# A change to a kernel

A Trainium2 kernel in raw Bass. Each change is traced through the code before it is run; then its result is given, and at the end why.

## The inputs

From the reference program:

~~~python
kernel_name = 'mk_sandwich_d2_jaxref_r8_80c9d9'
~~~

The reference program's inputs, by name, type and shape:

~~~text
L0_attn_x: float32 [4, 1024, 128]
L0_attn_w_q: float32 [128, 1024]
L0_attn_w_k: float32 [128, 1024]
L0_attn_w_v: float32 [128, 1024]
L0_attn_w_u: float32 [1024, 128]
L0_attn_b_u: float32 [128]
L0_ffn_gate_w: float32 [128, 8]
L0_ffn_gate_b: float32 [8]
L0_ffn_rw1: float32 [8, 128, 256]
L0_ffn_rb1: float32 [8, 256]
L0_ffn_rw2: float32 [8, 128, 256]
L0_ffn_rb2: float32 [8, 256]
L0_ffn_rw3: float32 [8, 256, 128]
L0_ffn_rb3: float32 [8, 128]
L0_ffn_sw1: float32 [2, 128, 256]
L0_ffn_sb1: float32 [2, 256]
L0_ffn_sw2: float32 [2, 128, 256]
L0_ffn_sb2: float32 [2, 256]
L0_ffn_sw3: float32 [2, 256, 128]
L0_ffn_sb3: float32 [2, 128]
L1_attn_norm1_w: float32 [128]
L1_attn_norm2_w: float32 [128]
L1_attn_g_wq: float32 [128, 128]
L1_attn_g_kv_down: float32 [128, 32]
L1_attn_g_k_up: float32 [32, 32]
L1_attn_g_v_up: float32 [32, 32]
L1_attn_g_wo: float32 [128, 128]
L1_attn_l_wq: float32 [128, 128]
L1_attn_l_wk: float32 [128, 32]
L1_attn_l_wv: float32 [128, 32]
L1_attn_l_wo: float32 [128, 128]
L1_ffn_norm_gamma: float32 [128]
L1_ffn_slot_norm_gamma: float32 [128]
L1_ffn_slot_embeds: float32 [8, 64, 128]
L1_ffn_w1: float32 [8, 128, 512]
L1_ffn_b1: float32 [8, 512]
L1_ffn_w2: float32 [8, 512, 128]
L1_ffn_b2: float32 [8, 128]
~~~

## The kernel

This version passes the check below. Parts that the changes do not touch are left out, as marked.

~~~python
import numpy as np
import concourse.bass as bass
from concourse import mybir
from contextlib import ExitStack
F32 = mybir.dt.float32
F32R = mybir.dt.float32r
BF16 = mybir.dt.bfloat16
U32 = mybir.dt.uint32
ALU = mybir.AluOpType
ACT = mybir.ActivationFunctionType
AX = mybir.AxisListType
ds = bass.ds
P = 128
BATCH, SEQ, D = 4, 1024, 128
NB = SEQ // P
NBLK = BATCH * NB
HALF = 512
LN_EPS = 1e-5
class Chain:
    def __init__(self, eng, sem, base=0):
        self.eng, self.sem, self.base, self.n = eng, sem, base, 0
    def did(self, ins):
        ins.then_inc(self.sem, 1)
        self.n += 1
    def settle(self):
        self.eng.wait_ge(self.sem, self.base + self.n)
def split_passes(hi_lo_a, hi_lo_b):
    (ah, al), (bh, bl) = hi_lo_a, hi_lo_b
    return [(ah, bh), (ah, bl), (al, bh)]
NORM_STEPS = 2 * NB + 5
def layernorm_parts(dve, chain, x_of, out_of, t, count):
    def statistics(blks):
        for blk in blks:
            chain.did(dve.bn_stats(t.stats[:, blk, :], x_of(blk)))
    def variance():
        chain.settle()
        mean_e, sq_e, mean_o, sq_o = (t.stats[:, :, c] for c in (1, 2, 4, 5))
        chain.did(dve.scalar_tensor_tensor(t.square[:], sq_e, D * LN_EPS, sq_o, ALU.add, ALU.add))
        chain.did(dve.tensor_tensor(t.gap[:], mean_e, mean_o, ALU.subtract))
        chain.did(dve.tensor_tensor(t.twice[:], mean_e, mean_o, ALU.add))
        chain.settle()
        chain.did(dve.scalar_tensor_tensor(t.gap[:], t.gap[:], 0.25, t.gap[:], ALU.mult, ALU.mult))
        chain.did(dve.tensor_scalar(t.mean[:], t.twice[:], 0.5, None, ALU.mult))
        chain.settle()
        dve.scalar_tensor_tensor(t.var[:], t.square[:], 1.0 / D, t.gap[:], ALU.mult, ALU.add).then_inc(t.var_ready, 1)
    def normalize(blks):
        dve.wait_ge(t.rstd_ready, count + 1)
        for blk in blks:
            chain.did(dve.tensor_scalar(out_of(blk), x_of(blk), t.mean[:, blk:blk + 1], t.rstd[:, blk:blk + 1],
                                        ALU.subtract, ALU.mult))
    quarters = [range(blk, blk + 2) for blk in range(0, NB, 2)]
    return [*(lambda q=q: statistics(q) for q in quarters), variance,
            *(lambda q=q: normalize(q) for q in (range(0, 4), range(4, NB))), chain.settle]
def layernorm(*args):
    for part in layernorm_parts(*args):
        part()
def inverse_root(pool, t, minus_half, count):
    pool.wait_ge(t.var_ready, count + 1)
    pool.tensor_tensor(t.rstd[:], t.var[:], minus_half, ALU.pow).then_inc(t.rstd_ready, 1)
class NormTiles:
    def __init__(self, ctx, nc, name):
        sb = lambda n, shape: ctx.enter_context(nc.sbuf_tensor(f"{name}_{n}", shape, F32))
        sem = lambda n: ctx.enter_context(nc.semaphore(f"{name}_{n}"))
        self.stats = sb("stats", [P, NB, 6])
        self.square, self.gap, self.twice, self.mean, self.var, self.rstd = (
            sb(n, [P, NB]) for n in ("square", "gap", "twice", "mean", "var", "rstd"))
        self.var_ready, self.rstd_ready, self.chain = sem("var_ready"), sem("rstd_ready"), sem("chain")
A_HEADS, A_HD = 16, 64
PAIRS = A_HEADS // 2
ALL_PAIRS = BATCH * PAIRS
HALVES = 2 * BATCH
KEYS_SCALE = 1.0 / A_HD
A_UNITS = [[(0, 0, 0, 512)], [(1, 0, 128, 384)], [(2, 0, 256, 256), (3, 256, 384, 128)],
           *([(j, 0, 0, 512)] for j in range(5)), [(5, 0, 128, 384)], [(6, 0, 256, 256), (7, 256, 384, 128)]]
UNITS_A_PAIR = len(A_UNITS)
FIRST_OF_CHUNK, LAST_OF_CHUNK = (0, 3), (2, 9)
chunk_of = lambda u: 0 if u < 3 else 1
width_of = lambda u: sum(w for _, _, _, w in A_UNITS[u])
diagonals = lambda u: [off for j, off, _, _ in A_UNITS[u] if j // 4 == chunk_of(u)]
CUTS_UP_TO = [sum(len(diagonals(v)) for v in range(u + 1)) for u in range(UNITS_A_PAIR)]
ADDS_UP_TO = [sum(len(A_UNITS[v]) for v in range(u + 1) if v not in FIRST_OF_CHUNK) for u in range(UNITS_A_PAIR)]
CUTS, ADDS = CUTS_UP_TO[-1], ADDS_UP_TO[-1]
IN_RING = [u for u in range(UNITS_A_PAIR) if u not in FIRST_OF_CHUNK]
RING = 4
MAX_UNITS = [[(0, 0, 0, 128), (1, 128, 0, 256)], [(2, 0, 0, 384)], [(3, 0, 0, 512)], [(4, 0, 0, 512)],
             [(5, 0, 0, 512)], [(4, 0, 512, 128), (5, 128, 512, 256)], [(6, 0, 0, 512)], [(6, 0, 512, 384)],
# ... lines 87 to 102 stand in the diff
    return [(half, n % 4 * 2 + s // 5)]
def outputs_of_slot(n, s):
    blocks = {7: (0,), 8: (1,), 9: (2, 3)}
    return [(n // PAIRS - 1, t) for t in blocks.get(s, ())] if n >= PAIRS and n % PAIRS == 0 else []
def inputs_of_slot(n, s):
    return [(n // PAIRS + 1, s // 9)] if n % PAIRS == 3 and n // PAIRS + 1 < BATCH and s in (7, 9) else []
def maxima_of_slot(n, table, s):
    if s not in table:
        return []
    ahead, k = table[s]
    return [(n + ahead, k)] if 0 <= n + ahead < ALL_PAIRS else []
def attention_layer0(nc, g):
    with ExitStack() as ctx:
        def sb(name, shape, dt=F32):
            return ctx.enter_context(nc.sbuf_tensor("a_" + name, shape, dt))
        def pb(name, shape):
            return ctx.enter_context(nc.psum_tensor("a_" + name, shape, F32))
        def sem(name):
            sems.append(nc.alloc_semaphore(name="a_" + name))
            return sems[-1]
        sems = []
        w_hl = sb("w_hl", [P, 6, D * 8], F32R)
        w_u = sb("w_u", [P, PAIRS, D])
        b_u = sb("b_u", [P, D])
        x_norm = sb("x_norm", [P, NB, D])
        y = x_norm
        xT_hi = [sb(f"xT_hi{i}", [P, SEQ], F32R) for i in range(2)]
        xT_lo = [sb(f"xT_lo{i}", [P, SEQ], F32R) for i in range(2)]
        q_hi = [sb(f"q_hi{i}", [P, SEQ], F32R) for i in range(2)]
        q_lo = [sb(f"q_lo{i}", [P, SEQ], F32R) for i in range(2)]
        k_hi = [sb(f"k_hi{i}", [P, SEQ], F32R) for i in range(2)]
        k_lo = [sb(f"k_lo{i}", [P, SEQ], F32R) for i in range(2)]
        v_half = [sb(f"v{i}", [P, NB, HALF]) for i in range(2)]
        first = [sb(f"first{c}", [P, 2, HALF]) for c in range(2)]
        ring = [sb(f"ring{i}", [P, 2, HALF]) for i in range(RING)]
        outT = sb("outT", [P, OUT_SLOTS, SEQ])
        row_inv = [sb(f"row_inv{c}", [P, HALF]) for c in range(2)]
        largest = sb("largest", [P, NB, 2])
        part_max = sb("part_max", [P, NB, 2])
        masked = [sb(f"masked{i}", [P, 2, (256, HALF)[i]], BF16) for i in range(2)]
        spread = sb("spread", [P, 4, P], F32R)
        shift = [sb(f"shift{c}", [P, HALF], F32R) for c in range(2)]
        minus_one = sb("minus_one", [P, P], F32R)
        ident_r = sb("ident_r", [P, P], F32R)
        ones = sb("ones", [P, A_HD])
        norm = NormTiles(ctx, nc, "a_norm")
        st_ps = [pb(f"st{i}", [P, 2, HALF]) for i in range(2)]
        mx_ps = pb("mx", [P, 2, HALF])
        o_ps = pb("o_ps", [P, HALF])
        p_ps = pb("p_ps", [P, HALF])
        raw = outT
        first_x_loaded, x_loaded = sem("first_x_loaded"), sem("x_loaded")
        loaded, split_hi, split_lo = sem("loaded"), sem("split_hi"), sem("split_lo")
        zeroed = sem("zeroed")
        xT_done, xT_hi_done, xT_lo_done = sem("xT_done"), sem("xT_hi_done"), sem("xT_lo_done")
        qk_done, qk_hi_done, qk_lo_done = sem("qk_done"), sem("qk_hi_done"), sem("qk_lo_done")
        v_done, v_kept = sem("v_done"), sem("v_kept")
        scored, exp_done, cut, added = sem("scored"), sem("exp_done"), sem("cut"), sem("added")
        maxed, max_read, max_ready = sem("maxed"), sem("max_read"), sem("max_ready")
        turned, shift_kept = sem("turned"), sem("shift_kept")
        pv_done, o_kept = sem("pv_done"), sem("o_kept")
        summed, sums_kept = sem("summed"), sem("sums_kept")
        inv_ready, out_kept = sem("inv_ready"), sem("out_kept")
        y_done, y_kept = sem("y_done"), sem("y_kept")
        rows_of = lambda h: slice(h * A_HD, (h + 1) * A_HD)
        def probs_of(n, u):
            if u in FIRST_OF_CHUNK:
                return first[chunk_of(u)]
            return ring[(n * len(IN_RING) + IN_RING.index(u)) % RING]
        with nc.Block() as block:
            @block.sync
            def _(sp):
                def fetch(batches, signal):
                    src = g.inputs["L0_attn_x"][batches[0]:batches[-1] + 1].rearrange("b (t p) n -> p (b t) n", p=P)
                    sp.dma_start(g.x[:, batches[0] * NB:(batches[-1] + 1) * NB, :], src).then_inc(signal, 16)
                fetch([0], first_x_loaded)
                for n, w in enumerate((g.inputs["L0_attn_w_q"], g.inputs["L0_attn_w_k"], g.inputs["L0_attn_w_v"])):
                    sp.dma_start(raw[:, n, :], w).then_inc(loaded, 16)
                fetch(range(1, BATCH), x_loaded)
                sp.dma_start(w_u[:], g.inputs["L0_attn_w_u"].rearrange("(t p) n -> p t n", p=P)).then_inc(x_loaded, 16)
                sp.dma_start(b_u[:], g.inputs["L0_attn_b_u"].partition_broadcast(P)).then_inc(x_loaded, 16)
            @block.scalar
            def _(act):
                act.activation(ident_r[:], g.ident[:], ACT.Copy)
                act.wait_ge(loaded, 3 * 16)
                for n in range(3):
                    act.activation(w_hl[:, 2 * n, :], raw[:, n, :], ACT.Copy).then_inc(split_hi, 1)
            @block.gpsimd
            def _(pool):
                pool.memset(spread[:].bitcast(F32), 0.0)
                pool.memset(ones[:], 1.0)
                pool.memset(minus_one[:].bitcast(F32), 0.0).then_inc(zeroed, 1)
                pool.wait_ge(zeroed, 1)
                for h in range(2):
                    pool.memset(minus_one[h * A_HD:h * A_HD + 1, :].bitcast(F32), -1.0).then_inc(zeroed, 1)
                    pool.wait_ge(zeroed, 2 + h)
                inverse_root(pool, norm, g.minus_half[:, 0:NB], 0)
            @block.vector
            def _(dve):
                dve.wait_ge(first_x_loaded, 16)
                layernorm(dve, Chain(dve, norm.chain), lambda blk: g.x[:, blk, :], lambda blk: x_norm[:, blk, :], norm, 0)
                for n in range(3):
                    dve.wait_ge(split_hi, n + 1)
                    dve.tensor_tensor(w_hl[:, 2 * n + 1, :], raw[:, n, :],
                                      w_hl[:, 2 * n, :].bitcast(F32), ALU.subtract).then_inc(split_lo, 1)
                dve.wait_ge(split_lo, 3)
        with nc.Block() as block:
            @block.gpsimd
            def _(pool):
                def cut_diagonals(n, u):
                    for i, off in enumerate(diagonals(u)):
                        block_on_diagonal = probs_of(n, u)[:, :, off:off + P]
                        pool.wait_ge(exp_done, n * UNITS_A_PAIR + u + 1)
                        pool.affine_select(block_on_diagonal, block_on_diagonal, pattern=[[0, 2], [1, P]],
                                           compare_op=ALU.is_ge, fill=0.0, base=0, channel_multiplier=-1).then_inc(cut, 1)
                def add_up(n, u):
                    c = chunk_of(u)
                    total = first[c]
                    before = n * ADDS + ADDS_UP_TO[u] - len(A_UNITS[u])
                    for i, (_, off, q, w) in enumerate(A_UNITS[u]):
                        pool.wait_ge(exp_done, n * UNITS_A_PAIR + u + 1)
                        pool.wait_ge(pv_done, n * UNITS_A_PAIR + FIRST_OF_CHUNK[c] + 1)
                        pool.wait_ge(cut, n * CUTS + CUTS_UP_TO[u])
                        if before + i:
                            pool.wait_ge(added, before + i)
                        pool.tensor_tensor(total[:, :, q:q + w], total[:, :, q:q + w], probs_of(n, u)[:, :, off:off + w],
                                           ALU.add).then_inc(added, 1)
                def scale_output(n, c):
                    out = outT[:, n % OUT_SLOTS, c * HALF:(c + 1) * HALF]
                    pool.wait_ge(o_kept, 2 * n + c + 1)
                    pool.wait_ge(inv_ready, 4 * (2 * n + c + 1))
                    pool.tensor_tensor(out, out, row_inv[c][:], ALU.mult).then_inc(out_kept, 1)
                normed = 1
                for n in range(ALL_PAIRS):
                    for u in range(UNITS_A_PAIR):
                        if n and u == 4:
                            scale_output(n - 1, 0)
                        if n and u == 7:
                            scale_output(n - 1, 1)
# ... lines 242 to 248 stand in the diff
                    scale_output(ALL_PAIRS - 1, c)
                inverse_root(pool, norm, g.minus_half[:, 0:NB], normed)
                assert normed == 2 * BATCH - 1
            @block.tensor
            def _(pe):
                shared = [None]
                def take_shared(user, count):
                    if shared[0]:
                        pe.wait_ge(*shared[0])
                    shared[0] = (user, count)
                def project(m, k):
                    b, half, qk = m // PAIRS, k // 2, 1 - k % 2
                    take_shared(qk_lo_done, 4 * m + k + 1)
                    if m % PAIRS == 0:
                        pe.wait_ge(xT_lo_done, 2 * b + 2)
                    cols = slice(half * HALF, (half + 1) * HALF)
                    w_hi, w_lo = (w_hl[:, 2 * qk + part, m % PAIRS * P:(m % PAIRS + 1) * P] for part in range(2))
                    todo = split_passes((w_hi, w_lo), (xT_hi[b % 2][:, cols], xT_lo[b % 2][:, cols]))
                    for i, (a, r) in enumerate(todo):
                        last = pe.matmul(p_ps[:], a, r, start=i == 0, stop=i == len(todo) - 1)
                    last.then_inc(qk_done, 1)
                def project_values(half, blk):
                    b = half // 2
                    take_shared(v_kept, NB * half + blk + 1)
                    pe.wait_ge(xT_lo_done, 2 * b + 2)
                    toks, cols = slice(blk * P, (blk + 1) * P), slice(half % 2 * HALF, (half % 2 + 1) * HALF)
                    todo = split_passes((xT_hi[b % 2][:, toks], xT_lo[b % 2][:, toks]), (w_hl[:, 4, cols], w_hl[:, 5, cols]))
                    for i, (a, r) in enumerate(todo):
                        last = pe.matmul(p_ps[:], a, r, start=i == 0, stop=i == len(todo) - 1)
                    last.then_inc(v_done, 1)
                def turn_input(b, c):
                    take_shared(xT_lo_done, 2 * b + c + 1)
                    pe.wait_ge(norm.chain, XN_CHAIN[b])
                    for t in range(4):
                        last = pe.transpose(p_ps[:, t * P:(t + 1) * P], x_norm[:, c * 4 + t, :], g.ident[:])
                    last.then_inc(xT_done, 1)
                def output(b, t):
                    take_shared(y_kept, 4 * b + t + 1)
                    pe.wait_ge(out_kept, 2 * PAIRS * (b + 1))
                    for i in range(2):
                        blk = 2 * t + i
                        for p in range(PAIRS):
                            last = pe.matmul(p_ps[:, i * P:(i + 1) * P],
                                             outT[:, (b * PAIRS + p) % OUT_SLOTS, blk * P:(blk + 1) * P], w_u[:, p, :],
                                             start=p == 0, stop=p == PAIRS - 1)
                    last.then_inc(y_done, 1)
                def add_rows(n, c):
                    pe.wait_ge(max_read, min(MAXES * (n + 2 if c else n + 1) + (0 if c else 3), MAXES * ALL_PAIRS))
                    pe.wait_ge(added, n * ADDS + ADDS_UP_TO[LAST_OF_CHUNK[c]])
                    for h in range(2):
                        last = pe.matmul(mx_ps[rows_of(h), 1, :], ones[:], first[c][:, h, :], start=True, stop=True)
                    last.then_inc(summed, 1)
                def maxima(m, k):
                    if m or k:
                        pe.wait_ge(max_read, m * MAXES + k)
                    if k == 0:
                        pe.wait_ge(qk_hi_done, 4 * m + 2)
                        if m:
                            pe.wait_ge(shift_kept, 2 * m)
                        if m > 1:
                            pe.wait_ge(sums_kept, 2 * (m - 1))
                    if k == 3:
                        pe.wait_ge(qk_hi_done, 4 * m + 4)
                        pe.wait_ge(shift_kept, 2 * m + 1)
                        if m:
                            pe.wait_ge(sums_kept, 2 * m - 1)
                    for i, off, key, w in MAX_UNITS[k]:
                        for h in range(2):
                            last = pe.matmul(mx_ps[:, h, off:off + w], q_hi[m % 2][rows_of(h), i * P:(i + 1) * P],
                                             k_hi[m % 2][rows_of(h), key:key + w], start=True, stop=True)
                    last.then_inc(maxed, 1)
                def turn_maxima(m, c):
                    pe.wait_ge(max_ready, 2 * m + c + 1)
                    for t in range(4):
                        last = pe.matmul(mx_ps[:, 0, t * P:(t + 1) * P], spread[:, t, :], ident_r[:],
                                         start=True, stop=True)
                    last.then_inc(turned, 1)
                def score(n, u):
                    c = chunk_of(u)
                    if n * UNITS_A_PAIR + u >= 2:
# ... lines 329 to 364 left out
                for n in range(-1, ALL_PAIRS + 1):
                    running, m = 0 <= n < ALL_PAIRS, n + 1
                    for s in range(UNITS_A_PAIR):
                        if running:
                            score(n, s)
                        for of, k in maxima_of_slot(n, MAXES_EARLY, s):
                            maxima(of, k)
                        if running and s > 0:
# ... lines 373 to 377 left out
                        if running and s == 2:
                            turn_maxima(n, 1)
                        if running and s == 5:
                            add_rows(n, 0)
                        if m < ALL_PAIRS and s == 5:
                            turn_maxima(m, 0)
                        if m < ALL_PAIRS and s in PROJECTIONS:
# ... lines 385 to 391 left out
                        for of, k in maxima_of_slot(n, MAXES_LATE, s):
                            maxima(of, k)
            @block.scalar
            def _(act):
# ... lines 396 to 408 left out
                    act.activation(shift[c][:], mx_ps[:, 0, :], ACT.Copy).then_inc(shift_kept, 1)
                def keep_output(n, c):
                    act.wait_ge(pv_done, n * UNITS_A_PAIR + LAST_OF_CHUNK[c] + 1)
                    act.activation(outT[:, n % OUT_SLOTS, c * HALF:(c + 1) * HALF], o_ps[:], ACT.Copy).then_inc(o_kept, 1)
                def keep_sums(n, c):
                    act.wait_ge(summed, 2 * n + c + 1)
                    if n:
                        act.wait_ge(out_kept, 2 * (n - 1) + c + 1)
                    act.activation(row_inv[c][:], mx_ps[:, 1, :], ACT.Copy).then_inc(sums_kept, 1)
                def exponentials(n, u):
                    act.wait_ge(scored, n * UNITS_A_PAIR + u + 1)
                    if u in FIRST_OF_CHUNK:
                        if n:
                            act.wait_ge(summed, 2 * (n - 1) + chunk_of(u) + 1)
                    elif n * len(IN_RING) + IN_RING.index(u) >= RING:
                        was_n, was_i = divmod(n * len(IN_RING) + IN_RING.index(u) - RING, len(IN_RING))
                        act.wait_ge(pv_done, was_n * UNITS_A_PAIR + IN_RING[was_i] + 1)
                        act.wait_ge(added, was_n * ADDS + ADDS_UP_TO[IN_RING[was_i]])
                    w = width_of(u)
                    act.activation(probs_of(n, u)[:, :, 0:w], st_ps[u % 2][:, :, 0:w], ACT.Exp).then_inc(exp_done, 1)
                for c in range(2):
                    keep_input(0, c)
                for n in range(-1, ALL_PAIRS + 1):
                    running, m = 0 <= n < ALL_PAIRS, n + 1
                    for s in range(UNITS_A_PAIR):
                        if running:
                            exponentials(n, s)
                        if n > 0 and s == 0:
                            keep_output(n - 1, 1)
                        if running and s == 3:
                            keep_output(n, 0)
                        if n > 0 and s == 2:
                            keep_sums(n - 1, 1)
                        if running and s == 2:
                            keep_shift(n, 1)
                        if running and s == 5:
                            keep_sums(n, 0)
                        if m < ALL_PAIRS and s == 5:
                            keep_shift(m, 0)
                        if m < ALL_PAIRS and s in PROJECTIONS:
                            keep_projection(m, PROJECTIONS[s])
                        for half, blk in values_of_slot(n, s):
                            keep_values(half, blk)
                        for b, c in inputs_of_slot(n, s):
                            keep_input(b, c)
            @block.vector
            def _(dve):
                def low_projection(m, k):
                    half, qk = k // 2, 1 - k % 2
                    cols = slice(half * HALF, (half + 1) * HALF)
                    dve.wait_ge(qk_hi_done, 4 * m + k + 1)
                    if qk:
                        ins = dve.scalar_tensor_tensor(k_lo[m % 2][:, cols], p_ps[:], KEYS_SCALE,
                                                       k_hi[m % 2][:, cols].bitcast(F32), ALU.mult, ALU.subtract)
                    else:
                        ins = dve.tensor_tensor(q_lo[m % 2][:, cols], p_ps[:], q_hi[m % 2][:, cols].bitcast(F32),
                                                ALU.subtract)
                    ins.then_inc(qk_lo_done, 1)
                def low_input(b, c):
                    cols = slice(c * HALF, (c + 1) * HALF)
                    dve.wait_ge(xT_hi_done, 2 * b + c + 1)
                    dve.tensor_tensor(xT_lo[b % 2][:, cols], p_ps[:], xT_hi[b % 2][:, cols].bitcast(F32),
                                      ALU.subtract).then_inc(xT_lo_done, 1)
                def read_maxima(m, k):
                    dve.wait_ge(maxed, m * MAXES + k + 1)
                    if k in PARTIAL:
                        i = MAX_UNITS[k][0][0]
                        last = dve.tensor_reduce(part_max[:, i, :], mx_ps[:], AX.X, ALU.max)
                    else:
                        for part, (i, off, key, w) in enumerate(reversed(MAX_UNITS[k])):
                            if i >= 4:
                                dve.wait_ge(max_read, m * MAXES + {4: 4, 5: 5, 6: 7, 7: 9}[i])
                            for h in range(2):
                                so_far = part_max[:, i, h:h + 1] if i >= 4 else -3e38
                                last = dve.tensor_tensor_reduce(masked[1 - part][:, h, 0:w], mx_ps[:, h, off:off + w],
                                                                g.mask_wide[:, HALF - w:HALF], 1.0, so_far, ALU.add,
                                                                ALU.max, largest[:, i, h:h + 1])
                    last.then_inc(max_read, 1)
                def spread_maxima(m, c):
                    dve.wait_ge(max_read, m * MAXES + (3 if c == 0 else MAXES))
# ... lines 489 to 495 stand in the diff
                    dve.reciprocal(row_inv[c][:, cols], row_inv[c][:, cols]).then_inc(inv_ready, 1)
                def add_bias(b, t):
                    dve.wait_ge(y_done, 4 * b + t + 1)
                    dve.tensor_tensor(y[:, 2 * t:2 * t + 2, :], p_ps[:, 0:2 * P].rearrange("p (t n) -> p t n", t=2),
                                      b_u[:].unsqueeze(1).to_broadcast([P, 2, D]), ALU.add).then_inc(y_kept, 1)
                chain = Chain(dve, norm.chain, NORM_STEPS)
                def normalized(b, count):
                    dve.wait_ge(x_loaded, 3 * 16)
                    return layernorm_parts(dve, chain, lambda blk: g.x[:, b * NB + blk, :],
                                           lambda blk: x_norm[:, blk, :], norm, count)
                def finished(b, count):
                    y_of = lambda blk: y[:, blk, :]
                    x_all = g.x[:, b * NB:(b + 1) * NB, :]
                    def residual():
                        chain.settle()
# ... lines 511 to 517 stand in the diff
                        return normalized(n // PAIRS + 1, count)
# ... lines 519 to 545 stand in the diff
                                invert_sums(n - back, c, quarter)
                        for piece in pieces[PIECES_BEFORE[s]:PIECES_BEFORE[s + 1] if s < 9 else len(pieces)]:
                            piece()
                for part in finished(BATCH - 1, 2 * BATCH - 1):
                    part()
        nc.clear_and_free_semaphores(sems)
        nc.all_engine_barrier()
E_ROUTED, E_SHARED = 8, 2
EXPERTS = E_ROUTED + E_SHARED
HID = 256
HB = HID // P
CHUNKS = NBLK * P // HALF
TOP = 8
def mixture_layer0(nc, g):
    with ExitStack() as ctx:
        def sb(name, shape, dt=F32):
            return ctx.enter_context(nc.sbuf_tensor("m_" + name, shape, dt))
        def sem(name):
            return ctx.enter_context(nc.semaphore("m_" + name))
        w12 = sb("w12", [P, EXPERTS, 2, HID])
        w3 = sb("w3", [P, EXPERTS, HB, D])
        w_hl = [sb(f"w_hl{i}", [P, 2, 2, HID], F32R) for i in range(2)]
        b12 = sb("b12", [P, 2, EXPERTS, HB])
        b3 = sb("b3", [EXPERTS, D])
        gate_hl = sb("gate_hl", [P, 2, E_ROUTED], F32R)
        gate_w = sb("gate_w", [P, E_ROUTED])
        gate_b = sb("gate_b", [E_ROUTED, 1])
        iota = sb("iota", [P, E_ROUTED])
        x_norm = sb("x_norm", [P, NB, D])
        xT_hi = sb("xT_hi", [P, NBLK * P], F32R)
        xT_lo = sb("xT_lo", [P, NBLK * P], F32R)
        acc = sb("acc", [P, NBLK, D])
        gates = sb("gates", [P, NBLK, EXPERTS])
        norm = NormTiles(ctx, nc, "m_norm")
        loaded, prepared = sem("loaded"), sem("prepared")
        lg_kept, small_loaded = sem("lg_kept"), sem("small_loaded")
        xT_done, xT_hi_done, xT_lo_done = sem("xT_done"), sem("xT_hi_done"), sem("xT_lo_done")
        lg_done, lgT_kept, turned, gexp_ready, gexp_done = (sem(n) for n in (
            "lg_done", "lgT_kept", "turned", "gexp_ready", "gexp_done"))
        gates_turned, gatesT_kept, b3_done, b3_kept = (sem(n) for n in (
            "gates_turned", "gatesT_kept", "b3_done", "b3_kept"))
        w_free, w_hi_done, w_split = sem("w_free"), sem("w_hi_done"), sem("w_split")
        up_done, silu_done, glu_done = sem("up_done"), sem("silu_done"), sem("glu_done")
        down_done, weighed, added = sem("down_done"), sem("weighed"), sem("added")
        with ExitStack() as pctx:
            def psb(name, shape, dt=F32):
                return pctx.enter_context(nc.sbuf_tensor("m_" + name, shape, dt))
            lgT = psb("lgT", [E_ROUTED, SEQ])
            lg = psb("lg", [P, NBLK, E_ROUTED])
            top = psb("top", [P, NBLK, TOP])
            idx = psb("idx", [P, NBLK, TOP], U32)
            idx_f = psb("idx_f", [P, NBLK, 2])
            diff = psb("diff", [P, NBLK, E_ROUTED + 1])
            g_exp = psb("g_exp", [P, NBLK, E_ROUTED + 1])
            g_sum = psb("g_sum", [P, NBLK])
            weight = psb("weight", [P, NBLK, 2])
            hot = [psb(f"hot{i}", [P, NBLK, E_ROUTED]) for i in range(2)]
            gatesT = [psb(f"gatesT{i}", [EXPERTS, SEQ]) for i in range(2)]
            tr = [pctx.enter_context(nc.psum_tensor(f"m_tr{i}", [P, HALF], F32)) for i in range(2)]
            lg_ps = pctx.enter_context(nc.psum_tensor("m_lg_ps", [EXPERTS, SEQ], F32))
            lgt_ps = pctx.enter_context(nc.psum_tensor("m_lgt_ps", [P, HALF], F32))
            gt_ps = [pctx.enter_context(nc.psum_tensor("m_gt_ps", [EXPERTS, SEQ], F32)), lg_ps]
            NORMS = BATCH * NORM_STEPS
            GATES = 2 * NBLK + 10
            with nc.Block() as block:
                @block.sync
                def _(sp):
                    small = ((gate_w[:], g.inputs["L0_ffn_gate_w"]),
                             (gate_b[:], g.inputs["L0_ffn_gate_b"].rearrange("(e a) -> e a", a=1)),
                             (iota[:], g.inputs["c_iota"].partition_broadcast(P)),
                             (b3[0:E_ROUTED, :], g.inputs["L0_ffn_rb3"]), (b3[E_ROUTED:EXPERTS, :], g.inputs["L0_ffn_sb3"]))
                    for out, src in small:
                        sp.dma_start(out, src).then_inc(small_loaded, 16)
                    with nc.allow_non_contiguous_dma(reason="biases, one value per partition"):
                        for e0, n, letter in ((0, E_ROUTED, "r"), (E_ROUTED, E_SHARED, "s")):
                            for j in range(2):
                                src = g.inputs[f"L0_ffn_{letter}b{j + 1}"].rearrange("e (h p) -> p (e h)", p=P)
                                sp.dma_start(b12[:, j, e0:e0 + n, :].rearrange("p e h -> p (e h)"),
                                             src).then_inc(loaded, 16)
                                sp.dma_start(w12[:, e0:e0 + n, j, :], g.inputs[f"L0_ffn_{letter}w{j + 1}"]
# ... lines 626 to 690 left out
                def _(dve):
# ... lines 692 to 707 left out
                    largest = top[:, :, 0:1]
                    chain.did(dve.tensor_tensor(diff[:, :, 0:E_ROUTED], lg[:],
                                                largest.to_broadcast([P, NBLK, E_ROUTED]), ALU.subtract))
                    dve.tensor_tensor(diff[:, :, E_ROUTED:], top[:, :, 1:2], largest, ALU.subtract
# ... lines 712 to 738 left out
        with ExitStack() as ectx:
# ... lines 740 to 761 left out
            with nc.Block() as block:
# ... lines 763 to 823 left out
                def _(dve):
# ... lines 825 to 857 left out
                    def residual(t, chunks_added):
# ... lines 859 to 865 left out
                        parts = layernorm_parts(dve, chain, y_of, y_of, norm, t + BATCH)[:-1] + [add]
                        return [lambda: dve.wait_ge(added, chunks_added)] + parts
# ... lines 868 to 883 left out
def attention_layer1(nc, g, local):
    tag = "l_" if local else "g_"
    with ExitStack() as ctx:
# ... lines 887 to 977 left out
        parts = [p[:].rearrange("p (t h n) -> p t h n", t=NB, h=heads) for p in part]
# ... lines 979 to 1010 left out
        with nc.Block() as block:
            @block.gpsimd
            def _(pool):
# ... lines 1014 to 1016 left out
                def half_rotation(x, i):
                    pool.wait_ge(qk_kept, x * 2 + 2)
                    pool.tensor_tensor(parts[2 + i], (even, odd)[i], spread((sin, cos)[i]), ALU.mult).then_inc(half_rot, 1)
# ... lines 1020 to 1271 left out
            def _(dve):
# ... lines 1273 to 1285 left out
                def rotate(x, own):
# ... lines 1287 to 1290 left out
                    own.did(dve.tensor_tensor(parts[0], even, spread(cos), ALU.mult))
                    own.did(dve.tensor_tensor(parts[1], odd, spread(sin), ALU.mult))
                def sum_rotation(x, own):
# ... lines 1294 to 1297 left out
                    own.did(dve.tensor_tensor(t_even, parts[0], parts[1], ALU.subtract))
                    dve.wait_ge(half_rot, x * 2 + 2)
                    own.did(dve.tensor_tensor(t_odd, parts[2], parts[3], ALU.add))
# ... lines 1301 to 1406 left out
def soft_mixture(nc, g, out):
    with ExitStack() as ctx:
# ... lines 1409 to 1428 left out
        with ExitStack() as lctx:
# ... lines 1430 to 1457 left out
            with nc.Block() as block:
# ... lines 1459 to 1584 left out
                def _(dve):
# ... lines 1586 to 1608 left out
                    def batch(b, last):
# ... lines 1610 to 1616 left out
                        def largest(u):
# ... lines 1618 to 1625 left out
                        largest(0)
                        for u in range(UNITS):
# ... lines 1628 to 1636 left out
                            if u + 1 < UNITS:
                                largest(u + 1)
# ... lines 1639 to 1865 left out
~~~

## The check

Each version is built for the chip and then run in the instruction-level simulator with its race detector on. The run must end, and the outputs must be finite and agree with the reference within bounds. A version can fail by a data race, a semaphore race, a deadlock, NaN or inf, wrong values, a read of memory that it has not written, or a refusal by the build. The simulator fills memory that was never written with NaN and refuses most reads of bytes that still belong to an earlier tile. The race detector takes semaphore waits and drains, with what follows from them, as order. Queue order serves between TensorE's matmuls and transposes, except in the row-tile case below; on another engine it does not order a compute instruction's write after an earlier compute instruction's read, whatever the distance. It also counts as data races, when nothing orders them, two engines on one PSUM bank and 32-partition quadrant, reads included; two matmuls from different row tiles of one tiling mode into one bank and quadrant; and two Pool instructions in which different Q7 cores both read or both write the same 16 partitions, the cores being counted from each operand's start partition. A wait on an engine's compute instruction covers its earlier compute instructions. Most reads of SBUF or PSUM bytes last written under another tensor's name are refused, padding included.

## Change 1, to the kernel above

~~~diff
--- before.py
+++ after.py
@@ -87,16 +87,16 @@
              [(7, 0, 0, 512)], [(7, 0, 512, 512)]]
 MAXES = len(MAX_UNITS)
 PARTIAL = (3, 4, 6, 8)
-MAXES_EARLY = {3: (1, 0), 8: (1, 5)}
-MAXES_LATE = {0: (0, 8), 1: (0, 9), 3: (1, 1), 4: (1, 2), 6: (1, 3), 7: (1, 4), 8: (1, 6), 9: (1, 7)}
+MAXES_EARLY = {0: (0, 7), 3: (1, 0), 6: (1, 3), 7: (1, 4), 8: (1, 5), 9: (1, 6)}
+MAXES_LATE = {0: (0, 8), 1: (0, 9), 3: (1, 1), 4: (1, 2)}
 PROJECTIONS = {0: 0, 1: 1, 3: 2, 4: 3}
-INVERSES = {0: (1, 0, 2, 3), 2: (1, 0, 3, 4), 5: (1, 1, 0, 3), 6: (1, 1, 3, 4), 7: (0, 0, 0, 1), 9: (0, 0, 1, 2)}
+INVERSES = {2: (1, 0, 2, 4), 5: (1, 1, 0, 3), 6: (1, 1, 3, 4), 7: (0, 0, 0, 1), 9: (0, 0, 1, 2)}
 OUT_SLOTS = PAIRS + 1
 XN_CHAIN = [NORM_STEPS * (b + 1) + (NORM_STEPS + 1) * max(0, b - 1) for b in range(BATCH)]
 def values_of_slot(n, s):
     half = n // 4 + 1
     if n < 0:
-        groups = {4: (0, 1), 5: (2,), 6: (3, 4), 7: (5,), 8: (6,), 9: (7,)}
+        groups = {5: (0, 1, 2), 6: (3, 4), 7: (5,), 8: (6,), 9: (7,)}
         return [(0, blk) for blk in groups.get(s, ())]
     if half >= HALVES or s not in (2, 5):
         return []
@@ -242,7 +242,7 @@
                         cut_diagonals(n, u)
                         if u not in FIRST_OF_CHUNK:
                             add_up(n, u)
-                        if u == 8 and (n % PAIRS == 2 and n // PAIRS + 1 < BATCH or n % PAIRS == 1 and n > PAIRS):
+                        if u == 4 and (n % PAIRS == 2 and n // PAIRS + 1 < BATCH or n % PAIRS == 1 and n > PAIRS):
                             inverse_root(pool, norm, g.minus_half[:, 0:NB], normed)
                             normed += 1
                 for c in range(2):
@@ -489,7 +489,8 @@
                     if 2 * m + c:
                         dve.wait_ge(turned, 2 * m + c)
                     out = spread[:].rearrange("p t (h n) -> p t h n", h=2)[:, :, :, 0]
-                    dve.tensor_copy(out, largest[:, 4 * c:4 * c + 4, :]).then_inc(max_ready, 1)
+                    found = largest[:, 4 * c:4 * c + 4, :]
+                    dve.tensor_tensor(out, found, found, ALU.max).then_inc(max_ready, 1)
                 def invert_sums(n, c, quarter):
                     cols = slice(quarter * P, (quarter + 1) * P)
                     dve.wait_ge(sums_kept, 2 * n + c + 1)
@@ -511,7 +512,11 @@
                         chain.did(dve.tensor_tensor(x_all, x_all, y[:], ALU.add))
                         chain.settle()
                     parts = layernorm_parts(dve, chain, y_of, y_of, norm, count)[:-1] + [residual]
-                    return [lambda: dve.wait_ge(y_kept, 4 * b + 4)] + parts
+                    first_part = parts[0]
+                    def when_kept():
+                        dve.wait_ge(y_kept, 4 * b + 4)
+                        first_part()
+                    return [when_kept] + parts[1:]
                 def pieces_of(n):
                     count = 1 + n // PAIRS * 2
                     if n >= 0 and n % PAIRS == 2 and n // PAIRS + 1 < BATCH:
@@ -519,27 +524,27 @@
                     if n > PAIRS and n % PAIRS == 1:
                         return finished(n // PAIRS - 1, count - 1)
                     return []
-                PIECES_BEFORE = (0, 0, 1, 1, 2, 3, 3, 5, 6, 6)
+                PIECES_BEFORE = (0, 0, 1, 4, 5, 5, 5, 5, 6, 6)
                 for c in range(2):
                     low_input(0, c)
                 for n in range(-1, ALL_PAIRS + 1):
                     running, m = 0 <= n < ALL_PAIRS, n + 1
                     pieces = pieces_of(n)
                     for s in range(UNITS_A_PAIR):
-                        if running and s == 2:
-                            spread_maxima(n, 1)
-                        if m < ALL_PAIRS and s == 5:
-                            spread_maxima(m, 0)
                         for of, k in maxima_of_slot(n, MAXES_EARLY, s):
                             read_maxima(of, k)
+                        for of, k in maxima_of_slot(n, MAXES_LATE, s):
+                            read_maxima(of, k)
+                        if running and s == 1:
+                            spread_maxima(n, 1)
+                        if m < ALL_PAIRS and s == 4:
+                            spread_maxima(m, 0)
                         if m < ALL_PAIRS and s in PROJECTIONS:
                             low_projection(m, PROJECTIONS[s])
                         for b, c in inputs_of_slot(n, s):
                             low_input(b, c)
                         for b, t in outputs_of_slot(n, s):
                             add_bias(b, t)
-                        for of, k in maxima_of_slot(n, MAXES_LATE, s):
-                            read_maxima(of, k)
                         if s in INVERSES:
                             back, c, start, stop = INVERSES[s]
                             for quarter in range(start, stop) if 0 <= n - back < ALL_PAIRS else ():
~~~

### Trace

1. The diff, hunk by hunk.
 - Tables: `MAXES_EARLY` gains 0, 6, 7, 9 and `MAXES_LATE` loses 6 to 9 (`mx_ps`, `maxed`, `max_read`). `INVERSES` moves quarter 2 of chunk 0 from slot 0 to slot 2 (`row_inv`, `inv_ready`). `values_of_slot` for n = -1 moves blocks 0 and 1 from slot 4 to 5 (`p_ps`, `v_kept`).
 - Pool: `inverse_root` moves from u == 8 to u == 4 (`var_ready`, `rstd_ready`).
 - `spread_maxima`: `tensor_copy` becomes `tensor_tensor(out, found, found, ALU.max)`.
 - `finished`: the wait is fused into the first statistics part.
 - Vector loop: new `PIECES_BEFORE`; both groups of maxima reads come first; spreads move to slots 1 and 4, after the reads.

2. Are all ten units of a pair still issued once and in order? For pair m = n+1, PE issues k0 (slot 3 early), k1 (3 late), k2 (4 late), k3 to k6 (slots 6 to 9 early). In the next round come k7 (0 early), k8 (0 late), k9 (1 late). `turn_maxima(m, 0)` is at slot 5 after k2, and `turn_maxima(n, 1)` at slot 2 after k9. Trip n = -1 issues k0 to k6 of pair 0. Trip n = 31 issues only k7 to k9 of pair 31, as `0 <= n + ahead < ALL_PAIRS` drops pair 32. Vector reads in the same order, so `m * MAXES + k` counts agree.

3. Can Vector now wait for a late maximum before `low_projection`, while PE waits on that projection? In slots 0, 1, 3, 4 PE runs `project(m, k)` and then the late unit. Late `maxima` waits only on `max_read` for k = 8, 9, 1, 2, never on `qk_lo_done`. `project` itself waits for the earlier `p_ps` user: k=1 for k=0 (Vector slot 0), k=3 for k=2 (Vector slot 3). A second `p_ps` user in such a slot would close a cycle: PE would wait in `take_shared` for this slot's `low_projection`. From n = 0 on, values use slots 2 and 5, inputs 7 and 9, outputs 7 to 9. The one offender, n = -1 slot 4 with blocks 0 and 1, is just what the diff moves to slot 5. There the first value waits `qk_lo_done` 4, which Vector gives in slot 4. No cycle.

4. Two outputs in slot 9 need `add_bias` between them, and Vector first reads (m, 6). PE issues that unit early, before the outputs; its wait `max_read` 10m+6 is met in Vector slot 8. The same holds for inputs in slots 7 and 9. (0, 7) in slot 0 waits 10n+7, met by slot 9's read.

5. `spread_maxima(n, 1)` at slot 1 waits `max_read` 10n+10, given by k9 just above it, and `turned` 2n+1 from the previous slot 5. `spread_maxima(m, 0)` at slot 4 waits 10m+3, given by k2, and `turned` 2m from slot 2. PE's slot 5 and slot 2 turns then get `max_ready`. `add_rows(n, 0)` at slot 5 wants 10(n+1)+3, also met in slot 4.

6. Does an early k3 in slot 6 collide in `mx_ps`? Its waits, besides `max_read` 10m+3, are `qk_hi_done` 4m+4, `shift_kept` 2m+1 and `sums_kept` 2m-1. `keep_shift(m, 0)` and `keep_sums(n, 0)` give the last two in ACT slot 5, so ACT has left both banks. `keep_sums(n, 0)` waits `out_kept` 2n-1, from Pool's `scale_output(n-1, 0)` at u = 4, which needs `inv_ready` 4(2n-1). Vector reaches that in slot 2 with quarters 2 and 3. k0 keeps its waits `shift_kept` 2m and `sums_kept` 2(m-1). Call sites in the left-out PE lines 373 to 377 include the chunk-1 sums; `add_rows(n-1, 1)` waits `max_read` 10(n+1), so it follows k9's read wherever it stands, and ACT's slot 2 fits it.

7. Write-after-read on Vector, which queue order does not cover: `largest[:, 0:4]` is read by the spread and rewritten by (m+1, 0). That read waits `maxed`, whose matmul follows `turn_maxima(m, 0)`, which waited `max_ready`. The upper half is rewritten by k5 after `turn_maxima(n, 1)`. `part_max` is rewritten only after PE has waited for the consuming unit's `max_read`. Each is ordered through PE.

8. Is the new operand legal? Both inputs are the same SBUF [P,4,2] fp32 slice with the same start partition; the Trainium skill's VectorE pages make two SBUF inputs in different quadrants the hazard, and here they are equal. Output is the same strided F32R view. max(x, x) = x, so values do not change.

9. Inverses: chunk 0 quarters run at slots 7, 9, then 2, 2; chunk 1 at 5, 5, 5, 6. Chunk 0 reaches 4(2n-1) before chunk 1 begins, so Pool's counts hold. At n = 0, `n - back` is -1 and skips; at n = 32 pair 31 finishes at slots 2, 5, 6, before the outputs of slots 7 to 9.

10. Pieces: `normalized` has 4 + 1 + 2 + 1 = 8 parts, and `finished` now also 8. Slot 1 runs part 0, slot 2 parts 1 to 3, slot 3 part 4 (variance), slot 7 part 5, slot 9 parts 6 and 7. Nothing is skipped. Pool's `inverse_root` at u = 4 waits `var_ready` from Vector slot 3; Vector next waits `rstd_ready` in slot 7. Does Pool's stop starve slots up to 3? ACT's exponentials there wait on ring entries added in pair n-1 and on `summed` of n-1; PE's waits are likewise earlier. Pool's `scale_output(n-1, 0)` precedes it and needs Vector slot 2. No cycle. At u = 8 ACT needs unit 4 added, which precedes `inverse_root`.

11. Counts: Pool fires at n = 2, 9, 10, 17, 18, 25, taking `normed` 1 to 6; Vector uses 1, 2, 3, 4, 5, 6, and 7 after the loop. The assert sees 7. `XN_CHAIN[2]` = 63+22 = 85 equals 21 + 21 + 22 + 21 at n = 10, before the transposes at n = 11.

12. `rstd` rewritten earlier by Pool: variance calls `chain.settle()` before `var_ready`, covering former normalize reads. `var` is rewritten only after `rstd_ready` was waited. `x_norm` at n = 10 follows the settled residual of n = 9. `when_kept` still waits `y_kept` 4b+4 before its first read of `y`.

13. No fault was found. The riskiest change is Vector reading late maxima before the projection's low part; it is closed by late `maxima` waiting on `max_read` only and by values leaving slot 4. Left-out lines are the remaining doubt. The forecast is a pass.

Verdict before the run: it passes the check (chance of passing: 87 in 100).

### Result

The version passed the check.

## Why change 1 passed

A near version deadlocked:

~~~text
DeadlockException: Deadlock detected!
simulate(): machine quiescent with 27 timeline(s) still parked — deadlock:
  core 0 I-10498: parked on SemWait { wait: SyncWait { sync_type: semaphore, id: 116, ant_name: Some("a_v_done"), wait_mode: sem_ge_imm, wait_value: Some(1), wait_reg: None }, receive_overhead_ns: 8 }
  core 0 I-12558: parked on SemWait { wait: SyncWait { sync_type: semaphore, id: 122, ant_name: Some("a_maxed"), wait_mode: sem_ge_imm, wait_value: Some(3), wait_reg: None }, receive_overhead_ns: 7 }
[cut]
~~~

From that version to this one:

~~~diff
--- before.py
+++ after.py
@@ -97,5 +97,5 @@
     half = n // 4 + 1
     if n < 0:
-        groups = {4: (0, 1), 5: (2,), 6: (3, 4), 7: (5,), 8: (6,), 9: (7,)}
+        groups = {5: (0, 1, 2), 6: (3, 4), 7: (5,), 8: (6,), 9: (7,)}
         return [(0, blk) for blk in groups.get(s, ())]
     if half >= HALVES or s not in (2, 5):
~~~

The easiest place to break was Vector's new order. In slots 0, 1, 3 and 4 it reads the late maxima unit before `low_projection`, so PE must be able to issue that unit without this slot's low part. It can: for k = 8, 9, 1, 2 `maxima` waits only on `max_read`, as long as no second user of `p_ps` stands between `project` and the late unit.

The line that keeps this right is `groups = {5: (0, 1, 2), 6: (3, 4), 7: (5,), 8: (6,), 9: (7,)}`. The near version has `4: (0, 1)`. At n = -1, slot 4, `project(0, 3)` leaves `(qk_lo_done, 4)` in `shared`, so block 0 waits for it in `take_shared`. `low_projection(0, 3)` gives that count, but Vector first runs `read_maxima(0, 2)`, which needs `maxed` 3, and PE issues that unit later.

The message agrees: I-12558 is parked on `a_maxed` at 3, likely this read, and I-10498 on `a_v_done` at 1, likely the copy of value block 0. PE's own wait is not among the lines shown.

The rule comes from the code: each engine meets its waits in program order, so a cycle of waits never ends. A chip run of either version: not run.

The trace in hindsight. The forecast was right. Step 3 decided it: it named slot 4 of n = -1 and the wait on `qk_lo_done` 4 as the one cycle, which is the near version's deadlock. The recount agrees: `XN_CHAIN[2]` is 85, `normed` ends at 7, each list has 8 parts, and `k3` waits `sums_kept` 2m-1. Step 3 took from left-out PE lines that the values stand before the late maxima; the near run fits that. Step 6 touched left-out lines for the chunk-1 sums and tied them by `max_read` 10(n+1). Step 10's words that PE's waits are earlier rest partly on left-out lines of `score`. The pass settles these doubts for the simulator only.

To carry over. When one engine is made to wait for a later product before it frees a shared PSUM tile, check each slot, the prologue trip included, for another user of that tile that the producer issues before the product.
